# Z gate recurrence of the GRU loop: high and low parts of h multiplied in one matmul over two neighbouring PSUM columns and summed on the Vector engine

A Trainium2 kernel in raw Bass, reviewed for correctness before it was run.

## The reference

~~~python
import numpy as np
import jax
import jax.numpy as jnp
def _softmax(x, axis=-1):
    return jax.nn.softmax(x, axis=axis)
def _gelu(x):
    return jax.nn.gelu(x, approximate=True)
def _silu(x):
    return jax.nn.silu(x)
def _sigmoid(x):
    return jax.nn.sigmoid(x)
def _layernorm(x, axis=-1, eps=1e-05):
    m = jnp.mean(x, axis=axis, keepdims=True)
    v = jnp.var(x, axis=axis, keepdims=True)
    return (x - m) / jnp.sqrt(v + eps)
def _scatter_add(tgt, idx, src, axis=0):
    return tgt.at[idx].add(src)
def _segment_sum(src, seg, n):
    return jax.ops.segment_sum(src, seg, n)
kernel_name = 'mk_cond_resid_d2_seqx_r4_eb20ec'
def setup_inputs(seed: int=0):
    np.random.seed(seed)
    _w = jnp.asarray
    def _rec_inputs():
        import jax
        import jax.numpy as jnp
        _rk = jax.random.key(seed)
        x = -0.0001538 + 1 * jax.random.normal(jax.random.fold_in(_rk, 1), (2, 1024, 256), jnp.float32)
        _lenS = 1024 - jax.random.randint(jax.random.fold_in(_rk, 7), (2,), 0, max(1, 1024 // 4) + 1, jnp.int32)
        _lenS2 = 1024 - jax.random.randint(jax.random.fold_in(_rk, 8), (2,), 0, max(1, 1024 // 4) + 1, jnp.int32)
        cond_1024 = 0.00782532 + 1.00527 * jax.random.normal(jax.random.fold_in(_rk, 11), (2, 256), jnp.float32)
        return (x, cond_1024)
    x, cond_1024 = _rec_inputs()
    def _L0_cond_setup():
        import jax, jax.numpy as jnp
        import numpy as np
        NUM_EXPERTS = 4
        TOP_K = 2
        key = jax.random.key(seed)
        ks = jax.random.split(key, 16)
        B, L, D, E, H = (8, 192, 256, NUM_EXPERTS, 1024)
        s = 0.02
        return {'context_c': jax.random.normal(ks[0], (B, L, D), jnp.float32), 'time_cond': jax.random.normal(ks[1], (B, D), jnp.float32), 'gate_w': jax.random.normal(ks[2], (3 * D, E), jnp.float32) * s, 'gate_b': jnp.zeros((E,), jnp.float32), 'time_w': jax.random.normal(ks[3], (D, 2 * E), jnp.float32) * s, 'time_b': jnp.zeros((2 * E,), jnp.float32), 'ew1': jax.random.normal(ks[4], (E, D, H), jnp.float32) * s, 'eb1': jnp.zeros((E, H), jnp.float32), 'ew2': jax.random.normal(ks[5], (E, H, D), jnp.float32) * s, 'eb2': jnp.zeros((E, D), jnp.float32), 'sw1': jax.random.normal(ks[6], (D, H), jnp.float32) * s, 'sb1': jnp.zeros((H,), jnp.float32), 'sw2': jax.random.normal(ks[7], (H, D), jnp.float32) * s, 'sb2': jnp.zeros((D,), jnp.float32)}
    _L0_cond_all = _L0_cond_setup()
    _L0_cond_in = {k: v for k, v in _L0_cond_all.items() if k in ('gate_w', 'gate_b', 'time_w', 'time_b', 'ew1', 'eb1', 'ew2', 'eb2', 'sw1', 'sb1', 'sw2', 'sb2')}
    del _L0_cond_all
    def _L1_cond_setup():
        import jax, jax.numpy as jnp
        import numpy as np
        B, T, D_IN, V_IN, E = (64, 128, 256, 256, 256)
        key = jax.random.key(seed)
        ks = jax.random.split(key, 16)
        s = 0.01
        return {'video': jax.random.normal(ks[0], (B, V_IN), jnp.float32), 'seq': jax.random.normal(ks[1], (B, T, D_IN), jnp.float32), 'W_z': jax.random.normal(ks[2], (D_IN, E), jnp.float32) * s, 'U_z': jax.random.normal(ks[3], (E, E), jnp.float32) * s, 'C_z': jax.random.normal(ks[4], (V_IN, E), jnp.float32) * s, 'b_z': jnp.zeros((E,), jnp.float32), 'W_r': jax.random.normal(ks[5], (D_IN, E), jnp.float32) * s, 'U_r': jax.random.normal(ks[6], (E, E), jnp.float32) * s, 'C_r': jax.random.normal(ks[7], (V_IN, E), jnp.float32) * s, 'b_r': jnp.zeros((E,), jnp.float32), 'W': jax.random.normal(ks[8], (D_IN, E), jnp.float32) * s, 'U': jax.random.normal(ks[9], (E, E), jnp.float32) * s, 'C': jax.random.normal(ks[10], (V_IN, E), jnp.float32) * s, 'b': jnp.zeros((E,), jnp.float32)}
    _L1_cond_all = _L1_cond_setup()
    _L1_cond_in = {k: v for k, v in _L1_cond_all.items() if k in ('W_z', 'U_z', 'C_z', 'b_z', 'W_r', 'U_r', 'C_r', 'b_r', 'W', 'U', 'C', 'b')}
    del _L1_cond_all
    return {'x': x, 'cond_1024': cond_1024, 'L0_cond_gate_w': _L0_cond_in['gate_w'], 'L0_cond_gate_b': _L0_cond_in['gate_b'], 'L0_cond_time_w': _L0_cond_in['time_w'], 'L0_cond_time_b': _L0_cond_in['time_b'], 'L0_cond_ew1': _L0_cond_in['ew1'], 'L0_cond_eb1': _L0_cond_in['eb1'], 'L0_cond_ew2': _L0_cond_in['ew2'], 'L0_cond_eb2': _L0_cond_in['eb2'], 'L0_cond_sw1': _L0_cond_in['sw1'], 'L0_cond_sb1': _L0_cond_in['sb1'], 'L0_cond_sw2': _L0_cond_in['sw2'], 'L0_cond_sb2': _L0_cond_in['sb2'], 'L1_cond_W_z': _L1_cond_in['W_z'], 'L1_cond_U_z': _L1_cond_in['U_z'], 'L1_cond_C_z': _L1_cond_in['C_z'], 'L1_cond_b_z': _L1_cond_in['b_z'], 'L1_cond_W_r': _L1_cond_in['W_r'], 'L1_cond_U_r': _L1_cond_in['U_r'], 'L1_cond_C_r': _L1_cond_in['C_r'], 'L1_cond_b_r': _L1_cond_in['b_r'], 'L1_cond_W': _L1_cond_in['W'], 'L1_cond_U': _L1_cond_in['U'], 'L1_cond_C': _L1_cond_in['C'], 'L1_cond_b': _L1_cond_in['b']}
def reference(x, cond_1024, L0_cond_gate_w, L0_cond_gate_b, L0_cond_time_w, L0_cond_time_b, L0_cond_ew1, L0_cond_eb1, L0_cond_ew2, L0_cond_eb2, L0_cond_sw1, L0_cond_sb1, L0_cond_sw2, L0_cond_sb2, L1_cond_W_z, L1_cond_U_z, L1_cond_C_z, L1_cond_b_z, L1_cond_W_r, L1_cond_U_r, L1_cond_C_r, L1_cond_b_r, L1_cond_W, L1_cond_U, L1_cond_C, L1_cond_b):
    import jax
    import jax.numpy as jnp
    def _L0_cond_ref(context_c, time_cond, gate_w, gate_b, time_w, time_b, ew1, eb1, ew2, eb2, sw1, sb1, sw2, sb2):
        import jax, jax.numpy as jnp
        import numpy as np
        NUM_EXPERTS = 4
        TOP_K = 2
        B, L, D = context_c.shape
        E, K = (NUM_EXPERTS, TOP_K)
        L_head = L_wrist = L // 3
        head = context_c[:, :L_head]
        wrist = context_c[:, L_head:L_head + L_wrist]
        proprio = context_c[:, L_head + L_wrist:]
        full_agg = context_c.mean(axis=1)
        hp_agg = jnp.concatenate([head, proprio], axis=1).mean(axis=1)
        wp_agg = jnp.concatenate([wrist, proprio], axis=1).mean(axis=1)
        gate_in = jnp.concatenate([full_agg, hp_agg, wp_agg], axis=-1)
        gate_logits = gate_in @ gate_w + gate_b
        mod = jax.nn.silu(time_cond) @ time_w + time_b
        scale, shift = jnp.split(mod, 2, axis=-1)
        gate_logits = gate_logits * (1.0 + scale) + shift
        gate_scores = jax.nn.softmax(gate_logits, axis=-1)
        topk_w, topk_i = jax.lax.top_k(gate_scores, K)
        topk_w = topk_w / (topk_w.sum(axis=-1, keepdims=True) + 1e-08)
        onehot = (topk_i[..., None] == jnp.arange(E)[None, None, :]).astype(context_c.dtype)
        w_be = jnp.sum(topk_w[..., None] * onehot, axis=1)
        mask = np.ones((E, L), dtype=np.float32)
        mask[1, L_head:L_head + L_wrist] = 0.0
        mask[2, :L_head] = 0.0
        mask = jnp.asarray(mask)
        out = jnp.zeros_like(context_c)
        for e in range(E):
            h = jax.nn.gelu(context_c @ ew1[e] + eb1[e], approximate=True)
            y = h @ ew2[e] + eb2[e]
            out = out + w_be[:, e][:, None, None] * mask[e][None, :, None] * y
        shared = jax.nn.gelu(context_c @ sw1 + sb1, approximate=True) @ sw2 + sb2
        return out + shared
    def _L1_cond_ref(video, seq, W_z, U_z, C_z, b_z, W_r, U_r, C_r, b_r, W, U, C, b):
        import jax, jax.numpy as jnp
        import numpy as np
        B, T, D_IN, V_IN, E = (64, 128, 256, 256, 256)
        vz = video @ C_z + b_z
        vr = video @ C_r + b_r
        vh = video @ C + b
        xz = jnp.einsum('btd,de->bte', seq, W_z)
        xr = jnp.einsum('btd,de->bte', seq, W_r)
        xh = jnp.einsum('btd,de->bte', seq, W)
        def step(h, xs):
            xzt, xrt, xht = xs
            z = jax.nn.sigmoid(xzt + h @ U_z + vz)
            r = jax.nn.sigmoid(xrt + h @ U_r + vr)
            hh = jnp.tanh(xht + r * h @ U + vh)
            h_new = (1.0 - z) * h + z * hh
            return (h_new, h_new)
        h0 = jnp.zeros((seq.shape[0], U.shape[0]), seq.dtype)
        xs = (jnp.swapaxes(xz, 0, 1), jnp.swapaxes(xr, 0, 1), jnp.swapaxes(xh, 0, 1))
        _, out_t = jax.lax.scan(step, h0, xs)
        return jnp.swapaxes(out_t, 0, 1)
    x = x + _L0_cond_ref(x, cond_1024, L0_cond_gate_w, L0_cond_gate_b, L0_cond_time_w, L0_cond_time_b, L0_cond_ew1, L0_cond_eb1, L0_cond_ew2, L0_cond_eb2, L0_cond_sw1, L0_cond_sb1, L0_cond_sw2, L0_cond_sb2)
    x = x + _L1_cond_ref(cond_1024, x, L1_cond_W_z, L1_cond_U_z, L1_cond_C_z, L1_cond_b_z, L1_cond_W_r, L1_cond_U_r, L1_cond_C_r, L1_cond_b_r, L1_cond_W, L1_cond_U, L1_cond_C, L1_cond_b)
    return x
_drawn_inputs = setup_inputs
def setup_inputs(seed=0):
    import zlib
    import numpy as np
    out = dict(_drawn_inputs(seed))
    spreads = {'L0_cond_gate_b': (0.0, 2.0),
     'L0_cond_time_b': (0.0, 0.8),
     'L0_cond_eb1': (0.0, 0.371),
     'L0_cond_eb2': (0.0, 0.1),
     'L0_cond_sb1': (0.0, 0.1),
     'L0_cond_sb2': (0.0, 0.1),
     'L1_cond_b_z': (0.0, 2.0),
     'L1_cond_b_r': (0.0, 2.0),
     'L1_cond_b': (0.0, 0.1)}
    factors = {'L0_cond_gate_w': 64.0,
     'L1_cond_W_z': 7.171,
     'L1_cond_U_z': 43.974,
     'L1_cond_C_z': 8.0,
     'L1_cond_W_r': 23.462,
     'L1_cond_U_r': 64.0,
     'L1_cond_C_r': 27.024,
     'L1_cond_U': 4.077,
     'L0_cond_time_w': 5.751}
    for name, (base, spread) in spreads.items():
        noise = np.random.default_rng([zlib.crc32(name.encode()), seed]).standard_normal(out[name].shape)
        drawn = base * np.exp(spread * noise) if base else spread * noise
        out[name] = jnp.asarray(drawn.astype(out[name].dtype))
    for name, factor in factors.items():
        out[name] = (out[name] * factor).astype(out[name].dtype)
    return out
~~~

## The kernel before

This version passed the check below.

Parts that the change does not touch are left out, as marked.

~~~python
from contextlib import ExitStack
import numpy as np
import concourse.bass as bass
from concourse import mybir
ALU = mybir.AluOpType
ACT = mybir.ActivationFunctionType
AX = mybir.AxisListType
F32 = mybir.dt.float32
F16 = mybir.dt.float16
BF16 = mybir.dt.bfloat16
I32 = mybir.dt.int32
P = 128
GATES = 3
R, Z, C = range(GATES)
GAIN = 2.0 ** 12
FP16_MAX = 65504.0
TOKENS = 64
STEPS = 16
TILES_HELD = 12
FIRST_LAG = 10
LAG = 3
RANK = 512
FILL = 40
H_FILL = 20
IDLE_FILL = (256, 384)
IDLE_AT = 128
def moe_gru_kernel(nc, x, cond, gate_w, gate_b, time_w, time_b, ew1, eb1, ew2, eb2, sw1, sb1, sw2, sb2,
                   w_z, u_z, c_z, b_z, w_r, u_r, c_r, b_r, w_h, u_h, c_h, b_h, branch_mask, out):
    B, T, D = x.shape
    E, _, H = ew1.shape
    BR = E + 1
    KC = D // P
    CT = TOKENS
    CH = T // CT
    COLS = CT * B
    REGION = KC * COLS
    HT = H // P
    SC = STEPS * B
    ST = KC * B
    BODIES = CT // STEPS
    XT = T // P
    THIRD = T // 3
# ... lines 43 to 47 left out
    MASKED = {1: (THIRD, 2 * THIRD), 2: (0, THIRD)}
# ... lines 49 to 52 left out
    FIRST_BRANCHES = [e for e in (0, 1, 3, 4, 2) if any(on for *_, on in token_ranges(0, e))]
    TILES = [[(e, j) for e in (FIRST_BRANCHES if c == 0 else range(BR)) for j in range(HT)] for c in range(CH)]
    TILE0 = [sum(map(len, TILES[:c])) for c in range(CH + 1)]
    SCALED = {}
# ... lines 57 to 61 left out
    UP, DOWN, BIAS, TURN, PROJECT, IDLE = "up", "down", "bias", "turn", "project", "idle"
    SIDE = {(t, w): [] for t in range(CT) for w in range(2)}
    TURNS = [(t, 1) for t in range(1, CT, STEPS)]
# ... lines 65 to 74 left out
    for t in range(CT):
        for w in range(2):
            while units and len(SIDE[t, w]) < 1 + w:
                SIDE[t, w].append(units.pop(0))
                DOWN_STEP = t
    assert not units
    GELU_STEP = {}
# ... lines 82 to 85 left out
    RESIDUAL_STEP = DOWN_STEP + 1
# ... lines 87 to 92 left out
    SEEDS = {(24, 0): (C, 0), (26, 0): (C, 1), (24, 1): (R, 0), (26, 1): (R, 1), (28, 1): (Z, 0), (30, 1): (Z, 1)}
    ROW_B1, ROW_BG, ROW_COND = 0, BR * HT, BR * HT + GATES * KC
    ROWS = ROW_COND + B * KC
    ctx = ExitStack()
    with ctx:
        def sb(name, shape, dt=F32):
            return ctx.enter_context(nc.sbuf_tensor(name, shape, dt))
        def pb(name):
            return ctx.enter_context(nc.psum_tensor(name, [P, RANK], F32))
        def sem(name):
            return ctx.enter_context(nc.semaphore(name))
# ... lines 104 to 112 left out
        down_w = sb("down_w", [P, BR, HT, D])
        hidden = sb("hidden", [P, TILES_HELD, COLS])
        small_rows = sb("small_rows", [P, P])
        small_cols = sb("small_cols", [P, ROWS])
        wx = sb("wx", [P, GATES, KC, D])
        uf = sb("uf", [P, GATES, KC, D])
        cf = sb("cf", [P, GATES, KC, D])
        u_high = sb("u_high", [P, GATES, KC, D], F16)
        u_mid = sb("u_mid", [P, GATES, KC, D], F16)
        gate_bias = sb("gate_bias", [P, GATES, KC, B])
        out_feat = sb("out_feat", [P, 2, KC, SC])
        out_rows = sb("out_rows", [SC, 2, D])
# ... lines 125 to 134 left out
        h_unscale = sb("h_unscale", [P, 1])
        half_s = sb("half_s", [P, ST])
        seg_part = sb("seg_part", [P, KC * B, 8])
        agg = sb("agg", [P, 3, KC, B])
        cond_tanh = sb("cond_tanh", [P, B * KC])
        cond_silu = sb("cond_silu", [P, B * KC])
        modul = sb("modul", [B, 2 * E])
        logit = sb("logit", [B, E])
        small = sb("small", [B, 8])
        score = sb("score", [B, E])
        above = sb("above", [B, E, E])
        equal = sb("equal", [B, E, E])
        before = sb("before", [B, E, E])
        rank = sb("rank", [B, E])
        picked = sb("picked", [B, BR])
        spread = sb("spread", [B, BR, B])
        keep_warm = sb("keep_warm", [P, RANK], BF16)
        h_cur = sb("h_cur", [P, H_FILL // B, 2 * ST])
        h_low = sb("h_low", [P, H_FILL // B, ST], F16)
        p_cur = sb("p_cur", [P, KC, FILL])
        p_low = sb("p_low", [P, KC, FILL], F16)
        blend = sb("blend", [P, 2 * ST])
        half_h = sb("half_h", [P, ST])
        h_bits = h_cur[:, :, :].bitcast(BF16)
        p_bits = p_cur[:, :, :].bitcast(BF16)
        h_now = h_cur[:, 0, 1:2 * ST:2]
        h_high = h_bits[:, 0, 3:4 * ST:4]
        gate_ps = [pb("r_ps"), pb("z_ps"), pb("c_ps")]
        rc_tanh_ps = pb("rc_tanh_ps")
        z_tanh_ps = pb("z_tanh_ps")
        up_ps = [pb("up0_ps"), pb("up1_ps")]
        y_ps = pb("y_ps")
        turn_ps = [rc_tanh_ps, z_tanh_ps]
        tanh_r, tanh_z = rc_tanh_ps[:, 0:ST], z_tanh_ps[:, 0:ST]
        cand = rc_tanh_ps[:, 8:8 + 2 * ST]
        c_now = cand.rearrange("p (e two) -> p e two", two=2)[:, :, 1]
        blend_v = blend[:, :].rearrange("p (e two) -> p e two", two=2)
        rows_ps = z_tanh_ps[0:SC, 128:128 + D]
        gain = lambda g: 2.0 * GAIN if g == C else GAIN
        gate_v = [g[:, :].rearrange("p (r m t b) -> p r m t b", r=2, m=KC, b=B) for g in gate_ps]
        x_in = [sem(f"x_in{i}") for i in range(XT // 2)]
        small_in = sem("small_in")
# ... lines 177 to 203 left out
        exp_made = sem("exp_made")
        spread_made = sem("spread_made")
        weights_shared = sem("weights_shared")
        expert_w_made = sem("expert_w_made")
        rows_made = sem("rows_made")
        banks_marked = sem("banks_marked")
        rows_cleared = sem("rows_cleared")
        up_done = sem("up_done")
        gelu_done = sem("gelu_done")
        scaled_first = sem("scaled_first")
        scaled = sem("scaled")
        down_done = sem("down_done")
        feat_ready = sem("feat_ready")
        seeded = sem("seeded")
        preact = sem("preact")
        act_done = sem("act_done")
        part_ready = sem("part_ready")
        blended = sem("blended")
        body_added = sem("body_added")
        turned = sem("turned")
        turned_copied = sem("turned_copied")
        out_written = [sem(f"out_written{i}") for i in range(2)]
        PARTS_STEP = 4
        P_HIGH, P_LOW, H_HIGH, H_LOW = 1, 2, 3, 4
        BLEND_STEP = 3
        block = ctx.enter_context(nc.Block())
        def scale_tile(engine, c, n, e, done):
            some = token_ranges(c, e)
            for a, b, on in some:
                cols = hidden[:, n % TILES_HELD, a * B:b * B].rearrange("p (t b) -> p t b", b=B)
                w = (expert_w[:, e, :] if on else nothing[:, :]).unsqueeze(1).broadcast_to([P, b - a, B])
                ins = engine.tensor_tensor(cols, cols, w, ALU.mult)
            ins.then_inc(done, 1)
        @block.sync
        def _(sp):
            for i in range(XT // 2):
                for b in range(B):
                    sp.dma_start(x_rows[:, 2 * i:2 * i + 2, b, :],
                                 x[b, 2 * i * P:(2 * i + 2) * P, :].rearrange("(c p) d -> p c d", p=P)
                                 ).then_inc(x_in[i], 16)
            def load_mats(to, some, done):
                for g in range(GATES):
                    sp.dma_start(to[:, g, :, :], some[g].rearrange("(k p) n -> p k n", p=P)).then_inc(done, 16)
            def load_up(e):
                w1 = ew1[e, :, :] if e < E else sw1
                sp.dma_start(up_w[:, e, :, :], w1.rearrange("(k p) n -> p k n", p=P)).then_inc(up_in[e], 16)
            def load_down(e):
                w2 = ew2[e, :, :] if e < E else sw2
                sp.dma_start(down_w[:, e, :, :], w2.rearrange("(j p) n -> p j n", p=P)).then_inc(down_in[e], 16)
            first = FIRST_BRANCHES
# ... lines 254 to 296 left out
        def _(act):
            act.dma_start(small_rows[ROW_B1:ROW_B1 + E * HT, :],
                          eb1.rearrange("e (t p) -> (e t) p", p=P)).then_inc(small_in, 16)
            act.dma_start(small_rows[ROW_B1 + E * HT:ROW_B1 + BR * HT, :],
                          sb1.rearrange("(t p) -> t p", p=P)).then_inc(small_in, 16)
            for g in range(GATES):
                act.dma_start(small_rows[ROW_BG + g * KC:ROW_BG + (g + 1) * KC, :],
                              b_in[g].rearrange("(k p) -> k p", p=P)).then_inc(small_in, 16)
# ... lines 305 to 316 left out
            for i in range(XT):
# ... lines 318 to 321 left out
                if i == 3:
                    act.wait_ge(cols_copied, 1)
                    act.activation(cond_tanh[:, :], small_cols[:, ROW_COND:ROW_COND + B * KC], ACT.Tanh,
                                   scale=0.5).then_inc(silu_tanh, 1)
            def gelu(c, i):
                e, j = TILES[c][i]
                n = TILE0[c] + i
                if n >= TILES_HELD:
                    act.wait_ge(down_done, n - TILES_HELD + 1)
                act.wait_ge(up_done, n + 1)
                at = ROW_B1 + e * HT + j
                act.activation(hidden[:, n % TILES_HELD, :], up_ps[n % 2][:, 0:COLS], ACT.Gelu_apprx_tanh,
                               bias=small_cols[:, at:at + 1]).then_inc(gelu_done, 1)
            def gate_tanh(s, g):
                c, t = divmod(s, CT)
                act.wait_ge(preact, s * GATES + g + 1)
                act.activation((tanh_r, tanh_z, c_now)[g].rearrange("p (m b) -> p m b", b=B),
                               gate_v[g][:, c % 2, :, t, :], ACT.Tanh, scale=0.5 / GAIN).then_inc(act_done, 1)
            def copy_rows(n):
                act.wait_ge(turned, n + 1)
                if n >= 2:
                    act.wait_ge(out_written[n % 2], n // 2 * B * 16)
                act.activation(out_rows[:, n % 2, :], rows_ps, ACT.Copy).then_inc(turned_copied, 1)
            for i in range(len(TILES[0])):
                gelu(0, i)
                if i == 6:
                    act.wait_ge(logits_shifted, 1)
                    act.activation(score[:, :], logit[:, :], ACT.Exp).then_inc(exp_made, 1)
                if i in (24, 26, 28):
                    g = (i - 24) // 2
                    act.wait_ge(wx_in, 16 * GATES)
                    w = wx[:, g, :, :].rearrange("p k n -> p (k n)")
                    act.activation(w, w, ACT.Copy, scale=gain(g)).then_inc(wx_scaled, 1)
            for s in range(T):
                c, t = divmod(s, CT)
                gate_tanh(s, R)
                gate_tanh(s, Z)
# ... lines 359 to 363 left out
                    act.wait_ge(blended, (s + 1) * BLEND_STEP + 2)
                    copy_rows(s // STEPS - 1)
            copy_rows(CH * BODIES - 1)
        @block.vector
        def _(dve):
            chain = [0]
            def link(ins):
                chain[0] += 1
                ins.then_inc(setup_chain, 1)
                dve.wait_ge(setup_chain, chain[0])
            dve.memset(keep_warm[:, :], 1.0).then_inc(warm_made, 1)
            dve.memset(before[:, :, :], 0.0)
            dve.memset(nothing[:, :], 0.0)
            dve.memset(p_cur[:, :, :], 0.0)
            dve.memset(p_low[:, :, :], 0.0)
            dve.memset(h_low[:, :, :], 0.0)
            dve.memset(h_cur[:, :, :], 0.0).then_inc(part_ready, PARTS_STEP)
            dve.memset(blend[:, :], 0.0)
            link(dve.memset(picked[:, :], 1.0))
            dve.memset(half_h[:, :], 0.0).then_inc(blended, BLEND_STEP)
            for e in range(1, E):
                last = dve.memset(before[:, e, 0:e], 1.0)
            link(last)
            for q, (lo, hi) in enumerate(((0, 2 * P), (2 * P, THIRD), (THIRD, 4 * P), (4 * P, 2 * THIRD),
                                          (2 * THIRD, 6 * P), (6 * P, 7 * P), (7 * P, T))):
                if q == 2:
                    dve.wait_ge(rows_turned, 1)
                    dve.tensor_copy(small_cols[:, :], y_ps[:, 0:ROWS]).then_inc(cols_copied, 1)
                if q == 3:
                    dve.wait_ge(silu_tanh, 1)
                    link(dve.scalar_tensor_tensor(cond_silu[:, :], cond_tanh[:, :], 1.0,
                                                  small_cols[:, ROW_COND:ROW_COND + B * KC], ALU.add, ALU.mult))
                    dve.tensor_scalar(cond_silu[:, :], cond_silu[:, :], 0.5, None, ALU.mult).then_inc(silu_made, 1)
                dve.wait_ge(x_copied, -(-hi // P))
                last = dve.tensor_reduce(
                    seg_part[:, :, q].rearrange("p (k b) -> p k b", b=B),
                    feat[:, :, lo * B:hi * B].rearrange("p k (t b) -> p k b t", b=B), AX.X, ALU.add)
            link(last)
            flat = agg[:, :, :, :].rearrange("p s k b -> p s (k b)")
            dve.tensor_tensor(seg_part[:, :, 0], seg_part[:, :, 0], seg_part[:, :, 1], ALU.add)
            dve.tensor_tensor(seg_part[:, :, 2], seg_part[:, :, 2], seg_part[:, :, 3], ALU.add)
            link(dve.tensor_reduce(seg_part[:, :, 7], seg_part[:, :, 4:7], AX.X, ALU.add))
            dve.tensor_tensor(flat[:, 1, :], seg_part[:, :, 0], seg_part[:, :, 7], ALU.add)
            link(dve.tensor_tensor(flat[:, 2, :], seg_part[:, :, 2], seg_part[:, :, 7], ALU.add))
            link(dve.tensor_tensor(flat[:, 0, :], flat[:, 1, :], seg_part[:, :, 2], ALU.add))
            dve.tensor_scalar(flat[:, 0, :], flat[:, 0, :], 1.0 / T, None, ALU.mult)
            dve.tensor_scalar(flat[:, 1:3, :], flat[:, 1:3, :], 1.0 / (T - THIRD), None,
                              ALU.mult).then_inc(agg_made, 1)
            dve.wait_ge(logits_made, 1)
            link(dve.tensor_copy(modul[:, :], y_ps[0:B, 64:64 + 2 * E]))
            link(dve.tensor_scalar(modul[:, 0:E], modul[:, 0:E], 1.0, None, ALU.add))
            link(dve.tensor_tensor(logit[:, :], y_ps[0:B, 64 + 2 * E:64 + 3 * E], modul[:, 0:E], ALU.mult))
            link(dve.tensor_tensor(logit[:, :], logit[:, :], modul[:, E:2 * E], ALU.add))
            link(dve.tensor_reduce(small[:, 0:1], logit[:, :], AX.X, ALU.max))
            dve.tensor_scalar(logit[:, :], logit[:, :], small[:, 0:1], None, ALU.subtract
                              ).then_inc(logits_shifted, 1)
            dve.wait_ge(exp_made, 1)
            link(dve.tensor_reduce(small[:, 1:2], score[:, :], AX.X, ALU.add))
            link(dve.reciprocal(small[:, 2:3], small[:, 1:2]))
            link(dve.tensor_scalar(score[:, :], score[:, :], small[:, 2:3], None, ALU.mult))
# ... lines 424 to 427 left out
            link(dve.tensor_tensor(equal[:, :, :], equal[:, :, :], before[:, :, :], ALU.mult))
            link(dve.tensor_tensor(above[:, :, :], above[:, :, :], equal[:, :, :], ALU.add))
            link(dve.tensor_reduce(rank[:, :], above[:, :, :], AX.X, ALU.add))
            link(dve.scalar_tensor_tensor(picked[:, 0:E], rank[:, :], 1.5, score[:, :], ALU.is_lt, ALU.mult))
            link(dve.tensor_reduce(small[:, 3:4], picked[:, 0:E], AX.X, ALU.add))
            link(dve.tensor_scalar(small[:, 3:4], small[:, 3:4], 1e-8, None, ALU.add))
            link(dve.reciprocal(small[:, 4:5], small[:, 3:4]))
            link(dve.tensor_scalar(picked[:, 0:E], picked[:, 0:E], small[:, 4:5], None, ALU.mult))
# ... lines 436 to 449 left out
            dve.wait_ge(rows_cleared, 2)
            make_rows(0, CT).then_inc(rows_made, 1)
            def scale_first(lo, hi):
                for i in range(lo, hi):
# ... lines 454 to 457 left out
            scale_first(0, 6)
            dve.wait_ge(u_in_sem, 16 * GATES)
            link(dve.tensor_reduce(umax[:, :], uf[:, :, :, :].rearrange("p g k n -> p (g k n)"), AX.X,
                                   ALU.max, apply_absolute_value=True))
# ... lines 462 to 473 left out
            link(dve.reciprocal(w_scale[:, :], w_scale[:, :]))
            link(dve.tensor_scalar(w_scale[:, :], w_scale[:, :], 2.0 ** 14, GAIN * 2.0 ** -6, ALU.mult, ALU.min))
            link(dve.tensor_scalar(w_scale[:, :], w_scale[:, :], GAIN * 2.0 ** -14, None, ALU.max))
            link(dve.reciprocal(half_s[:, 0:1], w_scale[:, :]))
            link(dve.tensor_scalar(half_s[:, 0:1], half_s[:, 0:1], 0.5 * GAIN, None, ALU.mult))
            dve.tensor_copy(half_s[:, 1:ST], half_s[:, 0:1].broadcast_to([P, ST - 1]))
            dve.tensor_scalar(h_unscale[:, :], w_scale[:, :], 1.0 / GAIN, None, ALU.mult)
            def seed(c, g, m):
                dve.tensor_copy(gate_v[g][:, c % 2, m, :, :],
                                gate_bias[:, g, m, :].unsqueeze(1).broadcast_to([P, CT, B])).then_inc(seeded, 1)
            def mats(w, g):
                return w[:, g, :, :].rearrange("p k n -> p (k n)")
            for g in range(GATES):
                dve.tensor_scalar(mats(uf, g), mats(uf, g), w_scale[:, :], FP16_MAX, ALU.mult, ALU.min
                                  ).then_inc(u_chain, 1)
                scale_first(10 + 4 * g, 11 + 4 * g)
# ... lines 490 to 492 left out
                dve.wait_ge(u_chain, 2 * g + 2)
                dve.scalar_tensor_tensor(mats(u_mid, g), mats(uf, g), -FP16_MAX, mats(u_high, g), ALU.max,
                                         ALU.subtract).then_inc(u_split, 1)
                scale_first(12 + 4 * g, 14 + 4 * g)
            dve.wait_ge(gbias_made, 1)
            dve.wait_ge(banks_marked, 1)
            for g in range(GATES):
                for m in range(KC):
                    seed(0, g, m)
                    scale_first(22 + g * KC + m, 23 + g * KC + m)
            dve.memset(cand, 0.0)
            scale_first(28, len(TILES[0]))
            make_rows(CT, T).then_inc(rows_made, 1)
            def residual(c, k):
                if k == 0:
                    dve.wait_ge(down_done, TILE0[c + 1])
                here = feat[:, k, c * COLS:(c + 1) * COLS]
                dve.tensor_tensor(here, y_ps[:, k * COLS:(k + 1) * COLS], here, ALU.add).then_inc(feat_ready, 1)
            for k in range(KC):
                residual(0, k)
            def side(c, t, window):
                if c == CH - 1:
                    return
                if (t, window) in SEEDS:
                    seed(c + 1, *SEEDS[t, window])
                if t == RESIDUAL_STEP:
                    residual(c + 1, window)
            sq = lambda ap: ap.rearrange("p (m b) -> p m b", b=B)
            for s in range(T):
                c, t = divmod(s, CT)
                parts = s * PARTS_STEP
                dve.wait_ge(act_done, s * GATES + R + 1)
                dve.wait_ge(part_ready, parts + H_HIGH)
                dve.scalar_tensor_tensor(p_cur[:, :, 0:B], sq(tanh_r), 1.0, sq(h_now), ALU.add, ALU.mult
                                         ).then_inc(part_ready, 1)
                dve.wait_ge(part_ready, parts + PARTS_STEP + P_HIGH)
                dve.tensor_tensor(p_low[:, :, 0:B], p_cur[:, :, 0:B], p_bits[:, :, 1:2 * B:2], ALU.subtract
                                  ).then_inc(part_ready, 1)
                dve.wait_ge(act_done, s * GATES + Z + 1)
                dve.wait_ge(blended, (s + 1) * BLEND_STEP)
                dve.scalar_tensor_tensor(blend_v[:, :, 0], tanh_z, 1.0, half_s[:, :], ALU.add, ALU.mult
                                         ).then_inc(blended, 1)
                dve.scalar_tensor_tensor(blend_v[:, :, 1], tanh_z, 1.0, half_h[:, :], ALU.subtract, ALU.mult
                                         ).then_inc(blended, 1)
                side(c, t, 1)
                dve.wait_ge(act_done, s * GATES + C + 1)
                dve.wait_ge(blended, (s + 1) * BLEND_STEP + 2)
                dve.tensor_tensor_scan(h_cur[:, 0, :], cand, blend[:, :], 0.0, ALU.mult, ALU.add
                                       ).then_inc(part_ready, 1)
                dve.wait_ge(part_ready, parts + PARTS_STEP + H_HIGH)
                dve.tensor_tensor(h_low[:, 0, :], h_now, h_high, ALU.subtract).then_inc(part_ready, 1)
                dve.tensor_scalar(half_h[:, :], h_now, -0.5, None, ALU.mult).then_inc(blended, 1)
                body, row = divmod(s, STEPS)
                if row == 0 and body >= 2:
                    dve.wait_ge(turned, body - 1)
                last = dve.scalar_tensor_tensor(
                    out_feat[:, body % 2, :, row * B:(row + 1) * B], sq(h_now), h_unscale[:, :],
                    feat[:, :, s * B:(s + 1) * B], ALU.mult, ALU.add)
                if row == STEPS - 1:
                    last.then_inc(body_added, 1)
                if t < CT - 1:
                    side(c, t + 1, 0)
        @block.tensor
        def _(pe):
            mm = pe.matmul
            def idle(columns, bank=0, start=False):
                mm(up_ps[bank][:, IDLE_AT:IDLE_AT + columns], ident16[:, :], keep_warm[:, 0:columns],
                   start=start, stop=True, skip_group_check=True)
            pe.wait_ge(ident_made, 3)
            pe.wait_ge(warm_made, 1)
            for i in range(XT):
# ... lines 564 to 567 left out
                for k in range(KC):
                    for b in range(B):
                        at = (k * B + b) * P
                        last = pe.transpose(turn_ps[i % 2][:, at:at + P], x_rows[:, i, b, k * P:(k + 1) * P],
                                            ident[:, :])
                last.then_inc(x_turned, 1)
                for _ in range(2):
                    idle(IDLE_FILL[1], start=True)
                if i == 1:
                    pe.wait_ge(small_in, 16 * (2 + GATES + 1))
                    pe.transpose(y_ps[:, 0:ROWS], small_rows[0:ROWS, :], ident[0:ROWS, 0:ROWS]).then_inc(rows_turned, 1)
            pe.wait_ge(gate_in, 16 * 7)
            pe.wait_ge(silu_made, 1)
            silu_v = cond_silu[:, :].rearrange("p (b k) -> p k b", k=KC)
            for k in range(KC):
                mm(y_ps[0:B, 64:64 + 2 * E], silu_v[:, k, :], time_w_sb[:, k, :], start=(k == 0), stop=False,
                   skip_group_check=True)
            mm(y_ps[0:B, 64:64 + 2 * E], ones[0:1, 0:B], bias_row[:, 0:2 * E], start=False, stop=True,
               skip_group_check=True)
            cond_v = small_cols[:, ROW_COND:ROW_COND + B * KC].rearrange("p (b k) -> p k b", k=KC)
            def cond_part(g):
                for m in range(KC):
                    at = (g * KC + m) * B
                    for k in range(KC):
                        last = mm(gate_ps[0][:, at:at + B], cf[:, g, k, m * P:(m + 1) * P], cond_v[:, k, :],
                                  start=(g == 0 and m == 0 and k == 0), stop=(k == KC - 1),
                                  skip_group_check=True)
                return last
            def up(c, i, k):
                e, j = TILES[c][i]
# ... lines 598 to 606 left out
                if k == KC - 1:
                    last.then_inc(up_done, 1)
            def down(c, i, m):
                e, j = TILES[c][i]
# ... lines 611 to 622 left out
                if m == KC - 1:
                    last.then_inc(down_done, 1)
            def output_bias(c, m):
                if m == 0:
# ... lines 627 to 632 left out
            def project(c, g, m, k):
                at = (c % 2) * REGION + m * COLS
                mm(gate_ps[g][:, at:at + COLS], wx[:, g, k, m * P:(m + 1) * P], feat[:, k, c * COLS:(c + 1) * COLS],
                   start=False, stop=False, skip_group_check=True)
            def turn_body(n):
                pe.wait_ge(body_added, n + 1)
                for k in range(KC):
                    last = pe.transpose(rows_ps[:, k * P:(k + 1) * P], out_feat[:, n % 2, k, :], ident[:, :])
                last.then_inc(turned, 1)
            first_tiles = len(TILES[0])
            for i in range(first_tiles + FIRST_LAG):
# ... lines 644 to 646 left out
                if i == 4:
                    pe.wait_ge(agg_made, 1)
                    for q in range(3):
                        for k in range(KC):
                            mm(y_ps[0:B, 64 + 2 * E:64 + 3 * E], agg[:, q, k, :], gate_w_sb[:, q, k, :], start=False,
                               stop=False, skip_group_check=True)
                    mm(y_ps[0:B, 64 + 2 * E:64 + 3 * E], ones[0:1, 0:B], bias_row[:, 2 * E:3 * E], start=False,
                       stop=True, skip_group_check=True).then_inc(logits_made, 1)
                if i == 8:
                    pe.wait_ge(cond_mats_in, 16 * GATES)
                    cond_part(R)
                    cond_part(Z)
                    cond_part(C).then_inc(gbias_summed, 1)
                if i == FIRST_LAG:
                    pe.wait_ge(spread_made, 1)
                    mm(y_ps[:, 0:BR * B], ones[0:B, :], spread[:, :, :].rearrange("q e b -> q (e b)"),
                       start=True, stop=True, skip_group_check=True)
                    mm(y_ps[0:BR, 16:16 + B], picked[:, :], ident[0:B, 0:B], start=False, stop=True,
                       skip_group_check=True).then_inc(weights_shared, 1)
                if i == FIRST_LAG + 1:
                    for m in range(KC):
# ... lines 668 to 671 left out
                if i == FIRST_LAG + 8:
                    pe.wait_ge(gbias_made, 1)
                    pe.wait_ge(warm_made, 1)
                    for g in range(GATES):
                        last = mm(gate_ps[g][:, :], keep_warm[:, 0:P], keep_warm[:, :], start=True, stop=True,
                                  skip_group_check=True)
                    last.then_inc(banks_marked, 1)
            for m in range(KC):
                down(0, first_tiles - 1, m)
            pe.wait_ge(wx_scaled, GATES)
            pe.wait_ge(seeded, GATES * KC)
            for k in range(KC):
                pe.wait_ge(feat_ready, k + 1)
                for g in range(GATES):
                    for m in range(KC):
                        project(0, g, m, k)
            pe.wait_ge(u_split, GATES)
            HIGH_PRODUCTS = [(m, k, w) for m in range(KC) for k in range(KC) for w in (u_high, u_mid)]
            LOW_PRODUCTS = [(m, k, u_high) for m in range(KC) for k in range(KC)]
            def load(g, product):
                m, k, w = product
                pe.ldweights(w[:, g, k, m * P:(m + 1) * P])
            def multiply_loaded(to, weights, moving, stop):
                return pe.add_instruction(mybir.InstMatmult(
                    name=nc.get_next_instruction_name(), engine=mybir.EngineType.PE,
                    ins=[pe.lower_ap(moving), pe.lower_ap(weights, for_matmul_weights=True)],
                    outs=[pe.lower_ap(to)], start_tensor_calc=False, stop_tensor_calc=stop, ldweights=False,
                    tile_size=(P, P), tile_position=(0, 0), bass_skip_group_check=True))
            def recur(s, g, low, product, last_of_sum=False, loaded=False):
                m, k, w = product
                c, t = divmod(s, CT)
                at = (c % 2) * REGION + m * COLS + t * B
                width = B if last_of_sum else min(FILL if g == C else H_FILL, RANK - at)
                if g == C:
                    moving = p_low[:, k, 0:width] if low else p_bits[:, k, 1:2 * width:2]
                elif low:
                    moving = h_low[:, 0:width // B, k * B:(k + 1) * B]
                else:
                    moving = h_bits[:, 0:width // B, 4 * k * B + 3:4 * (k + 1) * B:4]
                if loaded:
                    return multiply_loaded(gate_ps[g][:, at:at + width], w[:, g, k, m * P:(m + 1) * P], moving,
                                           last_of_sum)
                return mm(gate_ps[g][:, at:at + width], w[:, g, k, m * P:(m + 1) * P], moving, start=False,
                          stop=last_of_sum, skip_group_check=True)
            def side(c, t, window):
                for what, *of in SIDE[t, window]:
                    if what == TURN:
                        n = c * BODIES + t // STEPS
                        if n > 0:
                            pe.wait_ge(blended, (c * CT + t + 1) * BLEND_STEP + 2)
                            if n > 1:
                                pe.wait_ge(turned_copied, n - 1)
                            turn_body(n - 1)
                    elif what == IDLE:
                        if c < CH - 1:
                            idle(IDLE_FILL[window], (TILE0[c + 1] + of[0]) % 2)
                    elif c < CH - 1:
                        i, k = of[0], of[1]
                        if what == UP:
                            up(c + 1, i, k)
                        elif what == DOWN:
                            down(c + 1, i, k)
                        elif what == BIAS:
                            output_bias(c + 1, k)
                        else:
                            g, m, k = of
                            if m == 0 and k == 0:
                                pe.wait_ge(feat_ready, (c + 2) * KC)
                                pe.wait_ge(seeded, (c + 2) * GATES * KC)
                            if g == Z and k == 0:
                                pe.wait_ge(act_done, (c * CT + t) * GATES + Z + 1)
                            project(c + 1, g, m, k)
                real = 0 if c == CH - 1 else sum(what != TURN for what, *_ in SIDE[t, window])
                turning = (t, window) in TURNS
                if real == 0 or c == CH - 1:
                    for _ in range(1 + window - turning):
                        idle(IDLE_FILL[window])
            for s in range(T):
                c, t = divmod(s, CT)
                parts = s * PARTS_STEP
                load(R, HIGH_PRODUCTS[0])
                pe.wait_ge(part_ready, parts + H_HIGH)
                recur(s, R, False, HIGH_PRODUCTS[0], loaded=True)
                for product in HIGH_PRODUCTS[1:]:
                    recur(s, R, False, product)
                load(R, LOW_PRODUCTS[0])
                pe.wait_ge(part_ready, parts + H_LOW)
                recur(s, R, True, LOW_PRODUCTS[0], loaded=True)
                for product in LOW_PRODUCTS[1:]:
                    last = recur(s, R, True, product, product is LOW_PRODUCTS[-1])
                last.then_inc(preact, 1)
                for product in HIGH_PRODUCTS:
                    recur(s, Z, False, product)
                for product in LOW_PRODUCTS:
                    last = recur(s, Z, True, product, product is LOW_PRODUCTS[-1])
                last.then_inc(preact, 1)
                side(c, t, 0)
                load(C, HIGH_PRODUCTS[0])
                pe.wait_ge(part_ready, parts + PARTS_STEP + P_HIGH)
                recur(s, C, False, HIGH_PRODUCTS[0], loaded=True)
                for product in HIGH_PRODUCTS[1:]:
                    recur(s, C, False, product)
                load(C, LOW_PRODUCTS[0])
                pe.wait_ge(part_ready, parts + PARTS_STEP + P_LOW)
                recur(s, C, True, LOW_PRODUCTS[0], loaded=True)
                for product in LOW_PRODUCTS[1:]:
                    last = recur(s, C, True, product, product is LOW_PRODUCTS[-1])
                last.then_inc(preact, 1)
                side(c, t, 1)
            turn_body(CH * BODIES - 1)
_INS = ['x', 'cond_1024', 'L0_cond_gate_w', 'L0_cond_gate_b', 'L0_cond_time_w', 'L0_cond_time_b',
# ... lines 783 to 786 left out
def kernel(**inputs):
    import concourse.bacc as bacc
    from concourse.bass_utils import run_bass_kernel_spmd
    nc = bacc.Bacc("TRN2", target_bir_lowering=False, num_devices=1)
    arrays = {f"in_{name}": np.ascontiguousarray(inputs[name]) for name in _INS}
    b, t, d = arrays["in_x"].shape
# ... lines 793 to 797 left out
    args = [nc.dram_tensor(name, a.shape, mybir.dt.from_np(a.dtype), kind="ExternalInput").ap()
            for name, a in arrays.items()]
    out = nc.dram_tensor("out", (b, t, d), F32, kind="ExternalOutput").ap()
    moe_gru_kernel(nc, *args, out)
    r = run_bass_kernel_spmd(nc, [arrays], core_ids=[0])
    return r.results[0]["out"]
~~~

## The change

The change shortens the Tensor engine's work for the Z gate in each recurrent step. The high part of h is copied to fp16 beside the low part in `h_two`. One `u_high` matmul per (m, k) then covers both parts, with the high product landing in column t-1 and the low product in column t. The Vector engine adds the two columns into `z_sum`, which feeds the tanh, and clears column t so that the next step can accumulate into it. Step 0 of a chunk has no earlier column and keeps separate products.

~~~diff
--- before.py
+++ after.py
@@ -149,9 +149,11 @@
         picked = sb("picked", [B, BR])
         spread = sb("spread", [B, BR, B])
         keep_warm = sb("keep_warm", [P, RANK], BF16)
         h_cur = sb("h_cur", [P, H_FILL // B, 2 * ST])
-        h_low = sb("h_low", [P, H_FILL // B, ST], F16)
+        h_two = sb("h_two", [P, 1 + H_FILL // B, ST], F16)
+        z_sum = sb("z_sum", [P, ST])
+        h_high16, h_low = h_two[:, 0, :], h_two[:, 1:, :]
         p_cur = sb("p_cur", [P, KC, FILL])
         p_low = sb("p_low", [P, KC, FILL], F16)
         blend = sb("blend", [P, 2 * ST])
         half_h = sb("half_h", [P, ST])
@@ -215,17 +217,18 @@
         down_done = sem("down_done")
         feat_ready = sem("feat_ready")
         seeded = sem("seeded")
         preact = sem("preact")
+        z_summed = sem("z_summed")
         act_done = sem("act_done")
         part_ready = sem("part_ready")
         blended = sem("blended")
         body_added = sem("body_added")
         turned = sem("turned")
         turned_copied = sem("turned_copied")
         out_written = [sem(f"out_written{i}") for i in range(2)]
-        PARTS_STEP = 4
-        P_HIGH, P_LOW, H_HIGH, H_LOW = 1, 2, 3, 4
+        PARTS_STEP = 6
+        P_HIGH, P_LOW, Z_CLEAR, H_HIGH, H_LOW, H_HIGH16 = 1, 2, 3, 4, 5, 6
         BLEND_STEP = 3
         block = ctx.enter_context(nc.Block())
         def scale_tile(engine, c, n, e, done):
             some = token_ranges(c, e)
@@ -333,11 +336,16 @@
                 act.activation(hidden[:, n % TILES_HELD, :], up_ps[n % 2][:, 0:COLS], ACT.Gelu_apprx_tanh,
                                bias=small_cols[:, at:at + 1]).then_inc(gelu_done, 1)
             def gate_tanh(s, g):
                 c, t = divmod(s, CT)
-                act.wait_ge(preact, s * GATES + g + 1)
-                act.activation((tanh_r, tanh_z, c_now)[g].rearrange("p (m b) -> p m b", b=B),
-                               gate_v[g][:, c % 2, :, t, :], ACT.Tanh, scale=0.5 / GAIN).then_inc(act_done, 1)
+                if g == Z:
+                    act.wait_ge(z_summed, s + 1)
+                    before_tanh = z_sum[:, :].rearrange("p (m b) -> p m b", b=B)
+                else:
+                    act.wait_ge(preact, s * GATES + g + 1)
+                    before_tanh = gate_v[g][:, c % 2, :, t, :]
+                act.activation((tanh_r, tanh_z, c_now)[g].rearrange("p (m b) -> p m b", b=B), before_tanh,
+                               ACT.Tanh, scale=0.5 / GAIN).then_inc(act_done, 1)
             def copy_rows(n):
                 act.wait_ge(turned, n + 1)
                 if n >= 2:
                     act.wait_ge(out_written[n % 2], n // 2 * B * 16)
@@ -375,9 +383,9 @@
             dve.memset(before[:, :, :], 0.0)
             dve.memset(nothing[:, :], 0.0)
             dve.memset(p_cur[:, :, :], 0.0)
             dve.memset(p_low[:, :, :], 0.0)
-            dve.memset(h_low[:, :, :], 0.0)
+            dve.memset(h_two[:, :, :], 0.0)
             dve.memset(h_cur[:, :, :], 0.0).then_inc(part_ready, PARTS_STEP)
             dve.memset(blend[:, :], 0.0)
             link(dve.memset(picked[:, :], 1.0))
             dve.memset(half_h[:, :], 0.0).then_inc(blended, BLEND_STEP)
@@ -524,11 +532,20 @@
                 dve.wait_ge(act_done, s * GATES + R + 1)
                 dve.wait_ge(part_ready, parts + H_HIGH)
                 dve.scalar_tensor_tensor(p_cur[:, :, 0:B], sq(tanh_r), 1.0, sq(h_now), ALU.add, ALU.mult
                                          ).then_inc(part_ready, 1)
+                dve.wait_ge(preact, s * GATES + Z + 1)
+                here = gate_v[Z][:, c % 2, :, :, :]
+                if t == 0:
+                    dve.tensor_copy(sq(z_sum[:, :]), here[:, :, 0, :]).then_inc(z_summed, 1)
+                else:
+                    dve.tensor_reduce(sq(z_sum[:, :]), here[:, :, t - 1:t + 1, :].rearrange("p m t b -> p m b t"),
+                                      AX.X, ALU.add).then_inc(z_summed, 1)
                 dve.wait_ge(part_ready, parts + PARTS_STEP + P_HIGH)
                 dve.tensor_tensor(p_low[:, :, 0:B], p_cur[:, :, 0:B], p_bits[:, :, 1:2 * B:2], ALU.subtract
                                   ).then_inc(part_ready, 1)
+                dve.wait_ge(z_summed, s + 1)
+                dve.memset(here[:, :, t, :], 0.0).then_inc(part_ready, 1)
                 dve.wait_ge(act_done, s * GATES + Z + 1)
                 dve.wait_ge(blended, (s + 1) * BLEND_STEP)
                 dve.scalar_tensor_tensor(blend_v[:, :, 0], tanh_z, 1.0, half_s[:, :], ALU.add, ALU.mult
                                          ).then_inc(blended, 1)
@@ -540,8 +557,9 @@
                 dve.tensor_tensor_scan(h_cur[:, 0, :], cand, blend[:, :], 0.0, ALU.mult, ALU.add
                                        ).then_inc(part_ready, 1)
                 dve.wait_ge(part_ready, parts + PARTS_STEP + H_HIGH)
                 dve.tensor_tensor(h_low[:, 0, :], h_now, h_high, ALU.subtract).then_inc(part_ready, 1)
+                dve.tensor_copy(h_high16, h_high).then_inc(part_ready, 1)
                 dve.tensor_scalar(half_h[:, :], h_now, -0.5, None, ALU.mult).then_inc(blended, 1)
                 body, row = divmod(s, STEPS)
                 if row == 0 and body >= 2:
                     dve.wait_ge(turned, body - 1)
@@ -686,8 +704,9 @@
                     for m in range(KC):
                         project(0, g, m, k)
             pe.wait_ge(u_split, GATES)
             HIGH_PRODUCTS = [(m, k, w) for m in range(KC) for k in range(KC) for w in (u_high, u_mid)]
+            MID_PRODUCTS = [(m, k, u_mid) for m in range(KC) for k in range(KC)]
             LOW_PRODUCTS = [(m, k, u_high) for m in range(KC) for k in range(KC)]
             def load(g, product):
                 m, k, w = product
                 pe.ldweights(w[:, g, k, m * P:(m + 1) * P])
@@ -712,8 +731,16 @@
                     return multiply_loaded(gate_ps[g][:, at:at + width], w[:, g, k, m * P:(m + 1) * P], moving,
                                            last_of_sum)
                 return mm(gate_ps[g][:, at:at + width], w[:, g, k, m * P:(m + 1) * P], moving, start=False,
                           stop=last_of_sum, skip_group_check=True)
+            def recur_two(s, product, last_of_sum):
+                m, k, w = product
+                c, t = divmod(s, CT)
+                at = (c % 2) * REGION + m * COLS + (t - 1) * B
+                width = 2 * B if last_of_sum else min(H_FILL, RANK - at)
+                return mm(gate_ps[Z][:, at:at + width], w[:, Z, k, m * P:(m + 1) * P],
+                          h_two[:, 0:width // B, k * B:(k + 1) * B], start=False, stop=last_of_sum,
+                          skip_group_check=True)
             def side(c, t, window):
                 for what, *of in SIDE[t, window]:
                     if what == TURN:
                         n = c * BODIES + t // STEPS
@@ -759,12 +786,19 @@
                 recur(s, R, True, LOW_PRODUCTS[0], loaded=True)
                 for product in LOW_PRODUCTS[1:]:
                     last = recur(s, R, True, product, product is LOW_PRODUCTS[-1])
                 last.then_inc(preact, 1)
-                for product in HIGH_PRODUCTS:
+                for product in MID_PRODUCTS:
                     recur(s, Z, False, product)
-                for product in LOW_PRODUCTS:
-                    last = recur(s, Z, True, product, product is LOW_PRODUCTS[-1])
+                if t == 0:
+                    for product in LOW_PRODUCTS:
+                        recur(s, Z, False, product)
+                    for product in LOW_PRODUCTS:
+                        last = recur(s, Z, True, product, product is LOW_PRODUCTS[-1])
+                else:
+                    pe.wait_ge(part_ready, parts + H_HIGH16)
+                    for product in LOW_PRODUCTS:
+                        last = recur_two(s, product, product is LOW_PRODUCTS[-1])
                 last.then_inc(preact, 1)
                 side(c, t, 0)
                 load(C, HIGH_PRODUCTS[0])
                 pe.wait_ge(part_ready, parts + PARTS_STEP + P_HIGH)
~~~

## The check

The check is the build for the chip, then a run in the instruction-level simulator with its race detector on. The run must end, and the outputs must be finite and agree with the reference within bounds. The ways it can end:

A. it passes
B. a data race: two accesses to the same memory (SBUF, PSUM or DRAM) that nothing orders, a PSUM bank conflict among them
C. a semaphore race: a wait that different increments can meet, or an increment or clear that is not ordered with a wait and can change what the wait sees
D. deadlock or hang: instructions wait on each other for ever, whether the build finds the cycle, the simulator stops, or the run times out
E. NaN or inf turns up in an output or on the way
F. wrong values: finite, but they differ from the reference by more than the check allows
G. a read of memory that was never written or still holds another tile's data, or an access out of bounds
H. the build refuses the kernel: no space, an operand or instruction that the hardware rules do not allow, or a check of the builder such as low-precision accumulation
I. the chip stops the program with an error

## The review, before the run

**Semaphore counts.** One step on the Vector engine raises `part_ready` six times: `p_cur`, `p_low`, the Z memset, the scan, `h_low`, `h_high16`. This matches `P_HIGH, P_LOW, Z_CLEAR, H_HIGH, H_LOW, H_HIGH16 = 1..6`. The initial memset adds 6, so step s begins at 6s+6. The waits at 6s+4, 6s+5, 6s+6, 6s+7 and 6s+8 each land on the intended increment. Back-to-back increments from one engine already occur in the old code (`feat_ready`, `preact`). `z_summed` rises once per step and is awaited as s+1.

**Deadlock.** The Vector engine now waits for `preact` 3s+2 before `p_low`. The Tensor engine reaches that value without needing P_HIGH of the same step. No cycle is found.

**`z_sum`.** It is written after `preact` and read by ScalarE after `z_summed`. It is rewritten only after `act_done` Z of the previous step. Safe.

**`h_two`.**
- Slot 0 is the fp16 high part, slot 1 the low part, and slots 2 to 10 stay zero.
- `recur_two` waits for `H_HIGH16`.
- The next rewrite follows the scan, which is behind `preact` Z. Safe.

**Indices.** For t=63, odd c and m=1, `at` = 256+128+124 = 508, so the width is min(20, 4) = 4, which is exactly the two columns needed. Filler columns receive zeros, including where they spill into the next m or region.

**Accumulation.** `banks_marked` has set the written bits of the whole bank, and Vector writes do not change them. Column t-1, cleared at step t-1, therefore accumulates from zero. The sum of the two columns holds seed, projection, `u_mid`·high, `u_high`·high and `u_high`·low. Stale values left in column t-1 are never read before the region is seeded again.

**Numerics.** The scaled h is at most about 2^14, so the bf16 high part fits fp16. Only tiny values lose bits.

**Z PSUM bank, step to step.** The reduce waits for `preact` Z. The next step's MID products wait for H_HIGH, which comes after the memset in `part_ready`. Z seeds are issued in window 1 before the scan, also ahead of H_HIGH. Safe.

**Z PSUM bank against the next chunk's projection.** This is the place that deserves the least trust. Near the end of each chunk, `side` issues `project(c + 1, Z, m, k)` into the same `gate_ps[Z]` bank. Its only guard against the current step is `pe.wait_ge(act_done, (c * CT + t) * GATES + Z + 1)`. That was sufficient while ScalarE was the last reader of the bank.

Now `act_done` Z proves only that `z_sum` was made and read, so it covers the reduce. The Vector engine touches the bank once more afterwards: `dve.memset(here[:, :, t, :], 0.0).then_inc(part_ready, 1)`. The memset follows `p_low` and raises `part_ready` to 6s+9.

The Tensor engine's last `part_ready` wait before window 1 is P_LOW, 6s+8. `Z_CLEAR` is never waited on. The next wait that covers it is H_HIGH of the following step, 6s+10. A projection in window 0 would have even less in front of it.

The bytes differ: the memset is in region c%2 and the projection in the other region. The bank and all four quadrants are the same. The Trainium skill's PSUM page says that two engines on one bank and quadrant at once collide even at disjoint columns.

In time the memset probably finishes first, since four C products stand between P_LOW and window 1. Nothing orders the pair, however. The old guard on the same projection covered an equally unlikely overlap, which suggests that the detector looks at ordering. A detector that looked only at overlap in time or at bytes would let this through.

**Build.** The 4-D PSUM reduce, the fp16 by fp16 matmul and the PSUM memset in fp32 are all legal forms. Extra space is a few bytes per partition and one semaphore.

Chances: A 26%, B 64%, C 3%, D 2%, E 0.5%, F 2%, G 0.5%, H 1.5%, I 0.5%.

Forecast: B

## The result

The version failed with a data race.

~~~text
PsumBankConflict: PSUM bank conflict (core 0): PE WRITE(z_ps) and the earlier DVE WRITE(z_ps) both use PSUM bank 1, partitions 0-31, and nothing orders them: the earlier instruction is DVE instruction #782 and engine PE is only synchronized with DVE instructions through #781. Two engines may not access one 2048-byte PSUM bank within the same 32-partition quadrant at the same time, reads included and whether or not their bytes overlap (here partitions 0-127 on DVE and 0-127 on PE): the bank is one single-ported RAM per partition and the hardware does not arbitrate. On trn2 the NEFF runs to completion and NRT reports TRAINIUM_NC_ERROR_TYPE_PSUM_COLLISION (NRT_EXEC_COMPLETED_WITH_ERR, code 1004), a colliding read can return corrupted data and a colliding Activation or DVE write is mostly dropped; measured for every pairing of a PE write, an Activation read or write and a DVE read or write in one block, clean across quadrants and across banks. Order the two with a semaphore wait, or put them on different banks. (neuron-cc's scheduler fences such pairs, in a pass concourse does not run; Tile serializes the accesses to each PSUM bank.)
Prior Instruction I-11071 : DVE Memset wait:S[z_summed]>=61 out=[dt.float32@z_ps_set+120:[[512, 128], [128, 2], [1, 2]]] mode=Const constant=0  update:S[part_ready]++1
Current Instruction I-34603 :  PE Matmult wait:S[act_done]>=182 out=[dt.float32@z_ps_set+256:[[512, 128], [1, 128]]] in=[dt.float32@feat_set+128:[[4096, 128], [1, 128]], dt.float32@wx_set+512:[[1536, 128], [1, 128]]] start_tensor_calc=False stop_tensor_calc=False tile_size=(128, 128) tile_position=(0, 0) 
~~~

## The repair

A later version passed the same check. Against the failing version:

~~~diff
--- before.py
+++ after.py
@@ -760,19 +760,19 @@
                             down(c + 1, i, k)
                         elif what == BIAS:
                             output_bias(c + 1, k)
                         else:
                             g, m, k = of
                             if m == 0 and k == 0:
                                 pe.wait_ge(feat_ready, (c + 2) * KC)
                                 pe.wait_ge(seeded, (c + 2) * GATES * KC)
                             if g == Z and k == 0:
-                                pe.wait_ge(act_done, (c * CT + t) * GATES + Z + 1)
+                                pe.wait_ge(part_ready, (c * CT + t + 1) * PARTS_STEP + Z_CLEAR)
                             project(c + 1, g, m, k)
                 real = 0 if c == CH - 1 else sum(what != TURN for what, *_ in SIDE[t, window])
                 turning = (t, window) in TURNS
                 if real == 0 or c == CH - 1:
                     for _ in range(1 + window - turning):
                         idle(IDLE_FILL[window])
             for s in range(T):
                 c, t = divmod(s, CT)
                 parts = s * PARTS_STEP
~~~

## Why

The change moves the last access of each step to the Z gate's PSUM bank, and one wait on the Tensor engine still guards the old last access.

Before the change, `gate_tanh` read `gate_v[Z]` straight from PSUM. ScalarE's tanh was therefore the final reader of that bank in step s. The guard in `side`, `pe.wait_ge(act_done, (c * CT + t) * GATES + Z + 1)`, ordered the next chunk's Z projection after that read.

Now the tanh reads `z_sum`. The Vector engine reads PSUM in the reduce and then, after `p_low`, writes PSUM with `dve.memset(here[:, :, t, :], 0.0).then_inc(part_ready, 1)`. The `act_done` increment follows `z_summed`, so it proves that the reduce is finished. It proves nothing about the memset.

The tool's numbers place the pair in one step.
- The matmul waits for `act_done` >= 182. With `GATES` = 3 and Z = 1, 3s + 2 = 182 gives s = 60, so c = 0 and t = 60.
- The memset waits for `z_summed` >= 61, which is s + 1 for s = 60. It writes `z_ps` at offset 120, which is t * B = 60 * 2.
- The matmul writes offset 256, the other region of the bank, from `feat` at 128 and `wx` at 512. That is `project(1, Z, 0, 0)`.

The bytes do not overlap, but both writes use bank 1 on partitions 0 to 127.

The tool says that the Tensor engine is synchronized with the Vector engine through #781 and that the memset is #782. In code order the Vector instruction before the memset is the `p_low` subtraction. The Tensor engine waits for it through `P_LOW` before it reaches window 1. This fits a projection in window 1, one Vector instruction short of what is needed. The list that assigns projections to windows is among the lines left out, so the window is an inference.

`Z_CLEAR` was defined as a value of `part_ready`, but no line of the failing version waits for it.

The repair replaces the guard with `pe.wait_ge(part_ready, (c * CT + t + 1) * PARTS_STEP + Z_CLEAR)`. The initial memset adds 6 and each step adds 6, so step s takes `part_ready` from 6s + 6 to 6s + 12, and the Z memset brings it to 6s + 9. For s = 60 the wait is 61 * 6 + 3 = 369, exactly the memset's increment. The projection can no longer start while the memset is running.

Dropping the `act_done` wait loses nothing for this bank. ScalarE no longer reads it, and the reduce precedes the memset on the Vector engine, which itself waits for `z_summed`. No cycle arises either: the memset needs `preact` for Z and earlier values, all of which the Tensor engine has issued before `side`.

This is the only line of the repair, and it is a cure, since it orders the two accesses themselves. The repaired version passed, so the rest of the change (`h_two`, `recur_two`, the step-0 branch and the six-count `part_ready`) also meets the check.

The evidence does not settle whether the two writes would ever overlap in time. Four `LOW_PRODUCTS` of the C gate lie between the `P_LOW` wait and window 1, and the message speaks only of missing order.

## On a chip

It could do harm on a chip: the Trainium skill's PSUM page says that a Tensor write and a Vector write on one bank and quadrant at once raise the collision error even at disjoint columns, and that the Vector write is mostly dropped. Where a dropped memset leaves the old contents in column t, the reduce of the next step in the chunk would add them in again. No run shown establishes whether the two really meet in time.

## The review in hindsight

The review named the fault and forecast its letter. The deciding step was asking what the unchanged guard on `project(c + 1, Z, m, k)` still proves once the tanh reads `z_sum`: "`act_done` Z proves only that `z_sum` was made and read, so it covers the reduce."

It then listed the Tensor engine's `part_ready` waits with numbers, found P_LOW at 6s+8 against the memset at 6s+9, and observed that `Z_CLEAR` is never waited on. That agrees with the message's gap of one instruction, #781 against #782.

It also judged that the conflict goes by bank and quadrant, not by bytes, and that the detector looks at ordering and not at likely timing. The message states the first outright and, in speaking only of missing order, fits the second.

## What to carry to other kernels

When a change moves the last access to a PSUM bank from one engine to another, or adds an access after it, look up every wait that guarded the old last access, including waits in unchanged code such as prefetch or side work. Compare the value each one waits for with the increment of the new last access. Count by bank and quadrant: two engines at disjoint columns of one bank and quadrant still conflict. A named semaphore value that no line waits for is a cheap sign that an ordering may be missing.
